# A change to a kernel

A Trainium2 kernel in Tile for eight cores. Each change is traced through the code before it is run; then its result is given, and at the end why.

## The inputs

From the reference program:

~~~python
kernel_name = 'mk_adaln_d1_jaxref_r4_11f3d8'
~~~

The reference program's inputs, by name, type and shape, before any split over the cores:

~~~text
L0_attn_hidden_states: bfloat16 [4, 1024, 512]
L0_attn_q_w: bfloat16 [512, 512]
L0_attn_q_b: bfloat16 [512]
L0_attn_k_w: bfloat16 [32, 512]
L0_attn_k_b: bfloat16 [32]
L0_attn_v_w: bfloat16 [32, 512]
L0_attn_v_b: bfloat16 [32]
L0_attn_o_w: bfloat16 [512, 512]
L0_attn_o_b: bfloat16 [512]
L0_ffn_SU_ug: bfloat16 [512]
L0_ffn_SU_dp: bfloat16 [2048]
L0_ffn_Wscale_ug: bfloat16 [4096]
L0_ffn_Wscale_dp: bfloat16 [512]
L0_ffn_W_up: bfloat16 [2048, 512]
L0_ffn_W_gate: bfloat16 [2048, 512]
L0_ffn_W_down: bfloat16 [512, 2048]
L0_c: bfloat16 [4, 512]
L0_wmod: bfloat16 [512, 3072]
~~~

## The kernel

This version passes the check below.

~~~python
import math
from contextlib import ExitStack
from itertools import chain, islice
import ml_dtypes
import numpy as np
import concourse.bass as bass
from concourse import mybir
from concourse.libnrt import ArmIdentity
from concourse.replica_groups import get_dma_mask_from_physical
BF = mybir.dt.bfloat16
F32 = mybir.dt.float32
AF = mybir.ActivationFunctionType
OP = mybir.AluOpType
AX = mybir.AxisListType
def input_shard_spec():
    ab = ("core_a", "core_b")
    abh = ("core_a", "core_b", "hbm")
    return {
        "L0_attn_hidden_states": (ab, None, None),
        "L0_wmod": (None, abh),
        "L0_ffn_W_up": (abh, None),
        "L0_ffn_W_gate": (abh, None),
        "L0_ffn_W_down": (abh, None),
    }
def _had(n):
    h = np.array([[1.0]])
    while h.shape[0] < n:
        h = np.block([[h, h], [h, -h]])
    return h
def _consts():
    ident = np.eye(128)
    h128 = _had(128)
    a4 = np.zeros((128, 128))
    h4 = _had(4)
    for i in range(32):
        for c in range(4):
            for c2 in range(4):
                a4[i * 4 + c, c2 * 32 + i] = h4[c, c2]
    a16 = np.zeros((128, 128))
    h16 = _had(16)
    for d in range(8):
        for c in range(16):
            for c2 in range(16):
                a16[d * 16 + c, c2 * 8 + d] = h16[c, c2]
    k = np.arange(128)
    tri = (k[:, None] <= k[None, :]).astype(np.float64)
    return np.concatenate([ident, h128, a4, a16, tri], axis=1).astype(ml_dtypes.bfloat16)
def _flags():
    f = np.zeros((2, 128, 4))
    for p in range(2):
        for s in range(4):
            f[p, :, s] = 1.0 if (s % 2 == 1) == (p == 0) else 0.0
    return f.astype(ml_dtypes.bfloat16)
PLACE = {ArmIdentity(k, n=128).logical: ArmIdentity(k, n=128).pa for k in range(128)}
def _route(arm, rank):
    to = PLACE[arm.logical - arm.logical % 8 + rank]
    return to, get_dma_mask_from_physical(arm.pa.phys, to.phys)
def _arrivals(arm):
    first = arm.logical - arm.logical % 8
    return sum(bin(get_dma_mask_from_physical(PLACE[first + r].phys, PLACE[first].phys)).count("1") for r in range(1, 8))
RC_MIN, RC_MAX = 1e-30, 1e20
OWN = ([0, 3, 4, 7], [1, 2, 5, 6])
def kernel(tc, ins, outs):
    nc = tc.nc
    x_in = ins["L0_attn_hidden_states"]
    out = outs[0]
    pid = nc.partition_id()
    par = pid % 2
    cst_d = nc.inline_tensor(_consts(), name="cst_tab")
    flg_d = nc.inline_tensor(_flags(), name="flg_tab")
    with (
        ExitStack() as stack,
        tc.sbuf_pool(name="w", bufs=1) as P,
        tc.sbuf_pool(name="work", bufs=2) as W,
        tc.psum_pool(name="pS", bufs=2) as PS,
        tc.psum_pool(name="pA", bufs=1) as PA,
        tc.psum_pool(name="pM", bufs=3) as PM,
    ):
        slow = []
        def mm(name, dtype=F32, shape=None):
            if slow:
                return PS.tile(shape or [128, 512], dtype, name=name, tag="ps")
            return PM.tile(shape or [128, 512], dtype, name=name, tag="mm")
        cst = P.tile([128, 640], BF, name="cst")
        ident = cst[:, 0:128]
        h128 = cst[:, 128:256]
        a4 = cst[:, 256:384]
        a16 = cst[:, 384:512]
        tri = cst[:, 512:640]
        crow = P.tile([4, 512], BF, name="crow")
        wm = P.tile([128, 4, 384], BF, name="wm")
        xo = P.tile([128, 4, 512], BF, name="xo")
        kvw = P.tile([64, 512], BF, name="kvw")
        qw = P.tile([128, 4, 512], BF, name="qw", tag="t4")
        NR = 65
        rows = P.tile([NR, 128], BF, name="rows")
        vbr = P.tile([1, 32], BF, name="vbr")
        flg = P.tile([128, 4], BF, name="flg")
        raw = P.tile([128, 3, 8, 128], BF, name="raw", tag="t6")
        ow = P.tile([128, 4, 512], BF, name="ow")
        modx = P.tile([128, 8, 8], F32, name="modx")
        wug = [P.tile([128, 8, 2, 4, 128], BF, name=f"wug{h}") for h in range(2)]
        wdn = P.tile([128, 8, 16, 64], BF, name="wdn")
        gat = [P.tile([128, 8, 512], BF, name=f"gat{s}") for s in range(3)]
        gat3 = [P.tile([128, 8, 256], BF, name=f"gat3{c}") for c in range(2)]
        kTt = [P.tile([128, 512], BF, name=f"kT{t}") for t in range(2)]
        vxt = [P.tile([128, 4, 33], BF, name=f"vx{t}") for t in range(2)]
        cc = stack.enter_context(tc.collective(
            replica_groups=[list(range(8))],
            shared_outs=[modx[:], wug[0][:], wug[1][:], wdn[:], kTt[1][:], vxt[1][:]]
            + [g[:] for g in gat + gat3], sems=10))
        stack.enter_context(tc.manual_schedule(engines={
            mybir.EngineType.PE, mybir.EngineType.Activation, mybir.EngineType.DVE,
            mybir.EngineType.Pool, mybir.EngineType.SP}))
        def raw_src(n):
            return ins[n][:, :].flatten().rearrange("(g q p) -> q g p", q=128, p=128)
        for i, w in enumerate(("L0_ffn_W_up", "L0_ffn_W_gate")):
            nc.scalar.dma_start(out=raw[:, i, 0:4, :], in_=raw_src(w)[:, 0:4, :])
        rowsu = P.tile([4, 128], BF, name="rowsu")
        nc.gpsimd.dma_start(out=rowsu[:], in_=ins["L0_ffn_SU_ug"].rearrange("(c p) -> c p", p=128))
        ones = P.tile([128, 128], BF, name="ones")
        nc.vector.memset(ones[:], 1.0)
        warm = P.tile([128, 8], F32, name="warm")
        nc.scalar.activation(warm[:], ones[:, 0:8], AF.Tanh)
        mine_mod = P.tile([128, 8, 8], F32, name="mine_mod")
        nc.vector.memset(mine_mod[:], 0.0)
        vm = P.tile([128, 4, 33], BF, name="vm")
        nc.vector.memset(vxt[0][:, :, 32:33], 1.0)
        mhalf = P.tile([128, 4], F32, name="mhalf")
        nc.vector.memset(mhalf[:], -0.5)
        own_t = [par, 3 - par, par + 4, 7 - par]
        nc.sync.dma_start(out=crow[:], in_=ins["L0_c"][:, :])
        nc.sync.dma_start(out=cst[:], in_=cst_d[:, :])
        for s in range(4):
            nc.sync.dma_start(out=xo[:, s, :], in_=x_in[0, bass.ds(own_t[s] * 128, 128), :])
        nc.sync.dma_start(out=wm[:], in_=ins["L0_wmod"].rearrange("(k p) n -> p k n", p=128))
        nc.sync.dma_start(out=qw[:], in_=ins["L0_attn_q_w"].rearrange("(k p) n -> p k n", p=128))
        nc.sync.dma_start(out=kvw[0:32, :], in_=ins["L0_attn_k_w"][:, :])
        nc.sync.dma_start(out=kvw[32:64, :], in_=ins["L0_attn_v_w"][:, :])
        r0 = 0
        for n, k in (("L0_attn_q_b", 4), ("L0_ffn_SU_ug", 4), ("L0_ffn_SU_dp", 16), ("L0_attn_o_b", 4),
                     ("L0_ffn_Wscale_dp", 4), ("L0_ffn_Wscale_ug", 32)):
            q = nc.sync if k == 32 or n == "L0_ffn_SU_dp" else nc.gpsimd
            q.dma_start(out=rows[r0:r0 + k, :], in_=ins[n].rearrange("(c p) -> c p", p=128))
            r0 += k
        kb_row = ins["L0_attn_k_b"].rearrange("(o n) -> o n", o=1)
        nc.gpsimd.dma_start(out=rows[64:65, :].rearrange("o (g n) -> o g n", g=4),
                            in_=kb_row.unsqueeze(1).to_broadcast([1, 4, 32]))
        nc.sync.dma_start(out=vbr[:], in_=ins["L0_attn_v_b"].rearrange("(o n) -> o n", o=1))
        nc.sync.dma_start(out=ow[:], in_=ins["L0_attn_o_w"].rearrange("(k p) n -> p k n", p=128))
        nc.sync.dma_start(out=flg[:], in_=flg_d[bass.ds(par, 1), :, :].rearrange("o p f -> p (o f)"))
        class LN:
            def __init__(self, n):
                self.n = n
                self.mv = W.tile([128, 4, 2], F32, name="mv", bufs=3)
                self.rs = W.tile([128, 4], F32, name="rs", bufs=3)
                self.nm = W.tile([128, 4], F32, name="nm", bufs=3)
            def stat(self, i, src):
                st = W.tile([128, 6], F32, name="st", bufs=4)
                nc.vector.bn_stats(st[:], src)
                nc.vector.bn_aggr(self.mv[:, i, :], st[:])
            def root(self, a, b):
                ve = W.tile([128, 4], F32, name="ve", bufs=3)
                nc.vector.tensor_scalar(ve[:, a:b], self.mv[:, a:b, 1], 1e-5, 0.0, OP.add, OP.add)
                nc.gpsimd.tensor_tensor(out=self.rs[:, a:b], in0=ve[:, a:b], in1=mhalf[:, a:b], op=OP.pow)
            def neg(self, a, b):
                nc.vector.scalar_tensor_tensor(self.nm[:, a:b], self.mv[:, a:b, 0], -1.0, self.rs[:, a:b],
                                               OP.mult, OP.mult)
            def act(self, i, dst, src):
                nc.scalar.activation(dst, src, AF.Identity, bias=self.nm[:, i:i + 1], scale=self.rs[:, i:i + 1])
            def pool(self, i, dst, src):
                nc.gpsimd.tensor_scalar(dst, src, self.mv[:, i, 0:1], self.rs[:, i:i + 1], OP.subtract, OP.mult)
            def dve(self, i, dst, src):
                nc.vector.tensor_scalar(dst, src, self.mv[:, i, 0:1], self.rs[:, i:i + 1], OP.subtract, OP.mult)
        def heat(n):
            dum = mm("dum")
            for _ in range(n):
                nc.tensor.matmul(dum[:], ones[:], cst[:, 0:512], start=True, stop=True)
        mine_dn = P.tile([128, 16, 64], BF, name="mine_dn")
        mine_ug = [P.tile([128, 2, 4, 128], BF, name=f"mine_ug{h}") for h in range(2)]
        def send_ug(h):
            inc = cc.remote_dma_broadcast_einops(
                wug[h][:].rearrange("p r a c n -> p r (a c n)"), mine_ug[h][:].rearrange("p a c n -> p (a c n)"),
                remote_sem=cc.sems[1 + h], repeat="R p f -> S p R f")
            cc.wait_inc(cc.sems[1 + h], inc, acquire=[wug[h][:]])
        def ug_first(h, p1):
            for i in range(2):
                for g in range(4):
                    nc.tensor.matmul(p1[i][:, g, :], raw[:, i, 4 * h + g, :], a4, start=True, stop=True)
        def ug_copy(p1):
            s1s = []
            for i in range(2):
                s1 = W.tile([128, 4, 4, 32], BF, name="s1")
                nc.scalar.copy(s1[:].rearrange("p c g i -> p g c i"), p1[i].rearrange("p g (c i) -> p g c i", c=4))
                s1s.append(s1)
            return s1s
        def prep_ug(h):
            p1 = [mm("p1", shape=[128, 4, 128])[:] for _ in range(2)]
            ug_first(h, p1)
            yield
            s1s = ug_copy(p1)
            yield
            for i in range(2):
                p2 = mm("p2", shape=[128, 4, 128])
                nc.tensor.matmul(p2[:], h128, s1s[i][:], start=True, stop=True)
                nc.vector.tensor_tensor(out=mine_ug[h][:, i, :, :], in0=p2[:],
                                        in1=sus[:, 0:4].unsqueeze(2).to_broadcast([128, 4, 128]), op=OP.mult)
                if i == 0:
                    yield
            send_ug(h)
            yield
        def prep_dn():
            s1s = []
            for g4 in range(2):
                p1 = mm("p1", shape=[128, 4, 128])
                for g in range(4):
                    nc.tensor.matmul(p1[:, g, :], raw[:, 2, 4 * g4 + g, :], a16, start=True, stop=True)
                s1 = W.tile([128, 4, 128], BF, name="s1")
                nc.vector.tensor_copy(out=s1[:], in_=p1[:])
                s1s.append(s1)
                yield
            for g4 in range(2):
                p3 = mm("p3", shape=[128, 4, 16, 8])
                nc.tensor.matmul(p3[:], h128, s1s[g4][:], start=True, stop=True)
                nc.vector.tensor_tensor(
                    out=mine_dn[:].rearrange("p c (g d) -> p g c d", d=8)[:, 4 * g4:4 * g4 + 4, :, :],
                    in0=p3[:],
                    in1=sus[:, 4:20].unsqueeze(1).unsqueeze(3).to_broadcast([128, 4, 16, 8]), op=OP.mult)
                if g4 == 0:
                    yield
            inc = cc.remote_dma_broadcast_einops(
                wdn[:].rearrange("p r c n -> p r (c n)"), mine_dn[:].rearrange("p c n -> p (c n)"),
                remote_sem=cc.sems[3], repeat="R p f -> S p R f")
            cc.wait_inc(cc.sems[3], inc, acquire=[wdn[:]])
            yield
        qT = P.tile([128, 4, 512], BF, name="qT")
        def xn_t(ss, pts=None):
            pts = pts or [PS.tile([128, 2, 512], BF, name="pth", tag="ps") for _ in range(2)]
            for s in ss:
                for c in range(4):
                    nc.tensor.transpose(pts[c // 2][:, c % 2, 128 * s:128 * s + 128],
                                        xn[:, s, 128 * c:128 * c + 128], ident)
            return pts
        def h_evac(pts, act, c0, c1):
            for ch in range(4):
                dst, src = hT[:, ch, c0:c1], pts[ch // 2][:, ch % 2, c0:c1]
                if (ch < 2) == act:
                    if act:
                        nc.scalar.activation(dst, src, AF.Identity, bias=modc[:, SA + ch:SA + ch + 1],
                                             scale=modc[:, CA + ch:CA + ch + 1])
                    else:
                        nc.vector.tensor_scalar(dst, src, modc[:, CA + ch:CA + ch + 1],
                                                modc[:, SA + ch:SA + ch + 1], OP.mult, OP.add)
        def k_proj():
            pkk = PA.tile([128, 512], F32, name="pkk", tag="pa")
            for c0 in (0, 256):
                cs = slice(c0, c0 + 256)
                for k in range(4):
                    nc.tensor.matmul(pkk[:, cs], kwT[:, k, :, :], hT[:, k, cs], start=(k == 0), stop=(k == 3))
                nc.vector.tensor_scalar(kTt[0][:, cs], pkk[:, cs], cols[:, KB:KB + 1], 0.0, OP.add, OP.add)
                yield
        def to_sibling(sem, pairs):
            for arm in tc.SwitchCoreId([mybir.EngineType.Pool], n=128):
                to, mask = _route(arm, arm.logical % 8 ^ 1)
                for d, a in pairs:
                    cc.remote_dma(d, a, remote_sem=cc.sems[sem], pid=to.pnc, routing_id=to.rid, dma_engine_mask=mask)
                inc = len(pairs) * bin(mask).count("1")
            return inc
        def v_proj():
            pv = mm("pv", shape=[128, 4, 32])
            for s in range(4):
                for k in range(4):
                    nc.tensor.matmul(pv[:, s, :], hT[:, k, 128 * s:128 * s + 128], vwT[:, k, :],
                                     start=(k == 0), stop=(k == 3))
            nc.vector.tensor_tensor(out=vxt[0][:, :, 0:32], in0=pv[:],
                                    in1=vbb[:].unsqueeze(1).to_broadcast([128, 4, 32]), op=OP.add)
        def q_slot(s, share):
            c0 = 128 * s
            pqs = [mm("pq", shape=[128, 2, 128]) for _ in range(2)]
            for f in range(4):
                for k in range(4):
                    nc.tensor.matmul(pqs[f % 2][:, f // 2, :], qwT[:, k, 128 * f:128 * f + 128], hT[:, k, c0:c0 + 128],
                                     start=(k == 0), stop=(k == 3))
            for f in range(4):
                dst, src = qT[:, f, c0:c0 + 128], pqs[f % 2][:, f // 2, :]
                if share and f % 2 == 0:
                    nc.scalar.activation(dst, src, AF.Identity, bias=cols[:, f:f + 1], scale=1.0)
                else:
                    nc.vector.tensor_scalar(dst, src, cols[:, f:f + 1], 0.0, OP.add, OP.add)
        def q_two():
            for f in range(4):
                pq = mm("pq", shape=[128, 256])
                for k in range(4):
                    nc.tensor.matmul(pq[:], qwT[:, k, 128 * f:128 * f + 128], hT[:, k, 256:512],
                                     start=(k == 0), stop=(k == 3))
                nc.vector.tensor_scalar(qT[:, f, 256:512], pq[:], cols[:, f:f + 1], 0.0, OP.add, OP.add)
                yield
        gob = P.tile([128, 512], BF, name="gob")
        gb = P.tile([128, 512], F32, name="gb")
        woT = P.tile([128, 4, 512], BF, name="woT", tag="t4")
        xr = P.tile([128, 4, 512], BF, name="xr")
        def row_bcast(e, dst):
            dgs = []
            for o in range(4):
                dg = W.tile([128, 128], BF, name="dg", bufs=4)
                nc.gpsimd.tensor_scalar(dg[:], ident, brow[:, e, o:o + 1], 0.0, OP.mult, OP.add)
                dgs.append(dg)
            yield
            pb = mm("pb")
            for o in range(4):
                nc.tensor.matmul(pb[:, 128 * o:128 * o + 128], ones[:], dgs[o][:], start=True, stop=True)
            nc.vector.tensor_copy(out=dst[:], in_=pb[:])
            yield
        def xr_steps():
            for s in range(4):
                nc.gpsimd.tensor_tensor(out=xr[:, s, :], in0=xo[:, s, :], in1=gob[:], op=OP.add)
                yield
        def wo_steps():
            for o in range(4):
                nc.gpsimd.tensor_scalar(ow[:, o, :], ow[:, o, :], gates[:, 0, o:o + 1], 0.0, OP.mult, OP.add)
            yield
            for k in range(4):
                pt = mm("pto", BF, [128, 1024])
                for o in range(4):
                    nc.tensor.transpose(pt[:, 128 * o:128 * o + 128], ow[:, o, 128 * k:128 * k + 128], ident)
                nc.vector.tensor_copy(out=woT[:, k, :], in_=pt[:, 0:512])
                yield
        gates = P.tile([128, 2, 4], F32, name="gates")
        sgh = P.tile([128, 16], F32, name="sgh")
        wprod = P.tile([128, 16], F32, name="wprod")
        brow = P.tile([128, 2, 4], F32, name="brow")
        modc = P.tile([128, 24], F32, name="modc")
        SA, CA, GA, SB, CB, GB = (4 * v for v in range(6))
        QB, SUG, SDP, OB, WSD, WSU, WSG, KB = 0, 4, 8, 24, 28, 32, 48, 64
        pcT = mm("pcT", BF, [128, 4, 4])
        for k in range(4):
            nc.tensor.transpose(pcT[:, k, :], crow[:, 128 * k:128 * k + 128], ident[0:4, 0:4])
        cth = P.tile([128, 4, 4], F32, name="cth")
        nc.scalar.activation(cth[:], pcT[:], AF.Tanh, scale=0.5)
        csT = P.tile([128, 4, 4, 2], BF, name="csT")
        nc.vector.scalar_tensor_tensor(csT[:], cth[:].unsqueeze(3).to_broadcast([128, 4, 4, 2]), 1.0,
                                       pcT[:].unsqueeze(3).to_broadcast([128, 4, 4, 2]), OP.add, OP.mult)
        heat(3)
        pe1 = PS.tile([128, 2, 4, 128], F32, name="pe1", tag="ps")
        ug_first(0, [pe1[:, i, :, :] for i in range(2)])
        s1s = ug_copy([pe1[:, i, :, :] for i in range(2)])
        heat(1)
        psu = PA.tile([128, 4], BF, name="psu", tag="pa")
        nc.tensor.transpose(psu[:], rowsu[:], ident[0:4, 0:4])
        sug = P.tile([128, 4], F32, name="sug")
        nc.scalar.activation(sug[:], psu[:], AF.Copy, scale=1.0 / math.sqrt(512.0))
        pe2 = PS.tile([128, 2, 4, 128], F32, name="pe2", tag="ps")
        for i in range(2):
            nc.tensor.matmul(pe2[:, i, :, :], h128, s1s[i][:], start=True, stop=True)
        for i in range(2):
            for c in range(4):
                nc.scalar.activation(mine_ug[0][:, i, c, :], pe2[:, i, c, :], AF.Copy, scale=sug[:, c:c + 1])
        xn = P.tile([128, 4, 512], BF, name="xn", tag="t8a")
        hT = P.tile([128, 4, 512], BF, name="hT", tag="t8b")
        lo = LN(4)
        lo.stat(0, xo[:, 0, :])
        lo.stat(1, xo[:, 1, :])
        lo.root(0, 2)
        lo.stat(2, xo[:, 2, :])
        pmod = mm("pmod", shape=[128, 3, 8])
        for j in range(3):
            for k in range(4):
                nc.tensor.matmul(pmod[:, j, :], wm[:, k, 128 * j:128 * j + 128], csT[:, k, :, :],
                                 start=(k == 0), stop=(k == 3))
        lo.stat(3, xo[:, 3, :])
        nc.vector.tensor_scalar(mine_mod[:, :, 0:3], pmod[:].rearrange("p j s -> p s j"), 0.5, 0.0, OP.mult, OP.add)
        lo.root(2, 4)
        inc = cc.remote_dma_broadcast_einops(modx[:], mine_mod[:], remote_sem=cc.sems[0],
                                             rearrange="R p S f -> S p R f")
        cc.wait_inc(cc.sems[0], inc, acquire=[modx[:]])
        send_ug(0)
        lo.dve(0, xn[:, 0, :], xo[:, 0, :])
        lo.dve(1, xn[:, 1, :], xo[:, 1, :])
        lo.dve(2, xn[:, 2, :], xo[:, 2, :])
        lo.dve(3, xn[:, 3, :], xo[:, 3, :])
        qwT = P.tile([128, 4, 512], BF, name="qwT")
        kwT = P.tile([128, 4, 4, 32], BF, name="kwT")
        vwT = P.tile([128, 4, 32], BF, name="vwT")
        def qw_t(k, act):
            pt = mm("ptq", BF, [128, 1024])
            for o in range(4):
                nc.tensor.transpose(pt[:, 128 * o:128 * o + 128], qw[:, o, 128 * k:128 * k + 128], ident)
            if act:
                nc.scalar.copy(qwT[:, k, :], pt[:, 0:512])
            else:
                nc.vector.tensor_copy(out=qwT[:, k, :], in_=pt[:, 0:512])
        heat(3)
        prow = mm("prow", BF, [128, 1024])
        nc.tensor.transpose(prow[:, 0:NR], rows[:], ident[0:NR, 0:NR])
        cols = P.tile([128, NR], F32, name="cols")
        pvb = PA.tile([128, 32], F32, name="pvb", tag="pa")
        nc.tensor.matmul(pvb[:], ones[0:1, :], vbr[:], start=True, stop=True)
        vbb = P.tile([128, 32], F32, name="vbb")
        nc.vector.tensor_copy(out=cols[:], in_=prow[:, 0:NR])
        nc.vector.tensor_copy(out=vbb[:], in_=pvb[:])
        qw_t(0, True)
        pts = xn_t(range(0, 2))
        qw_t(1, True)
        pk = mm("pk", BF, [128, 1024])
        for k in range(4):
            nc.tensor.transpose(pk[:, 64 * k:64 * k + 64], kvw[:, 128 * k:128 * k + 128], ident[0:64, 0:64])
        pkv = pk[:, 0:256].rearrange("p (k t f) -> p k t f", k=4, t=2)
        nc.scalar.copy(kwT[:], pkv[:, :, 0, :].unsqueeze(2).to_broadcast([128, 4, 4, 32]))
        nc.scalar.copy(vwT[:], pkv[:, :, 1, :])
        xn_t(range(2, 4), pts)
        nc.vector.tensor_copy(out=modc[:].rearrange("p (r j) -> p r j", j=3), in_=modx[:, :, 0:3])
        for v in (CA, CB):
            nc.vector.tensor_scalar(modc[:, v:v + 4], modc[:, v:v + 4], 1.0, 0.0, OP.add, OP.add)
        sus = P.tile([128, 20], F32, name="sus")
        nc.vector.tensor_scalar(sus[:, 0:4], cols[:, SUG:SUG + 4], 1.0 / math.sqrt(512.0), 0.0, OP.mult, OP.add)
        nc.vector.tensor_scalar(sus[:, 4:20], cols[:, SDP:SDP + 16], 1.0 / math.sqrt(2048.0), 0.0, OP.mult, OP.add)
        for c in (0, 256):
            h_evac(pts, True, c, c + 256)
            h_evac(pts, False, c, c + 256)
        qw_t(2, False)
        qw_t(3, False)
        kp = k_proj()
        next(kp)
        G = nc.gpsimd
        for e, v in enumerate((GA, GB)):
            sg = W.tile([128, 4], F32, name="sg4")
            G.tensor_scalar(sg[:], modc[:, v:v + 4], 0.0, 0.0, OP.is_ge, OP.add)
            mg = W.tile([128, 4], F32, name="mg4")
            G.tensor_scalar(mg[:], modc[:, v:v + 4], 0.25, 0.0, OP.max, OP.add)
            ml = W.tile([128, 4], F32, name="ml4")
            G.tensor_scalar(ml[:], modc[:, v:v + 4], -0.25, 0.0, OP.min, OP.add)
            G.tensor_tensor(out=mg[:], in0=mg[:], in1=ml[:], op=OP.subtract)
            G.tensor_tensor(out=mg[:], in0=mg[:], in1=sg[:], op=OP.mult)
            G.tensor_tensor(out=gates[:, e, :], in0=mg[:], in1=ml[:], op=OP.add)
        G.tensor_tensor(out=brow[:, 0, :], in0=gates[:, 0, :], in1=cols[:, OB:OB + 4], op=OP.mult)
        G.tensor_tensor(out=brow[:, 1, :], in0=gates[:, 1, :], in1=cols[:, WSD:WSD + 4], op=OP.mult)
        ug1, pdn, wo = prep_ug(1), prep_dn(), wo_steps()
        ro, rb, xrs = row_bcast(0, gob), row_bcast(1, gb), xr_steps()
        next(ro)
        q_slot(0, True)
        next(kp)
        cc.wait_inc(cc.sems[8], to_sibling(8, [(kTt[1][:], kTt[0][:])]), acquire=[kTt[1][:]])
        next(wo)
        v_proj()
        cc.wait_inc(cc.sems[9], to_sibling(9, [(vxt[1][:], vxt[0][:])]), acquire=[vxt[1][:]])
        q2 = q_two()
        qTs = P.tile([128, 4, 384], BF, name="qTs")
        def swap(a, b):
            for h in (0, 64):
                nc.sync.dma_start(out=qTs[h:h + 64, :, a - 128:b - 128], in_=qT[64 - h:128 - h, :, a:b])
            yield
        def q_one():
            q_slot(1, False)
            yield from swap(128, 256)
            for i, w in enumerate(("L0_ffn_W_up", "L0_ffn_W_gate")):
                nc.sync.dma_start(out=raw[:, i, 4:8, :], in_=raw_src(w)[:, 4:8, :])
            nc.sync.dma_start(out=raw[:, 2, :, :], in_=raw_src("L0_ffn_W_down"))
            yield
        def vms():
            nc.gpsimd.tensor_tensor(out=vm[:], in0=vxt[1][:],
                                    in1=flg[:].unsqueeze(2).to_broadcast([128, 4, 33]), op=OP.mult)
            nc.vector.tensor_scalar(sgh[:], cols[:, WSG:WSG + 16], 0.5, 0.0, OP.mult, OP.add)
            nc.vector.tensor_tensor(out=wprod[:], in0=sgh[:], in1=cols[:, WSU:WSU + 16], op=OP.mult)
            yield
        scale = 1.0 / math.sqrt(32.0)
        t8a = P.tile([128, 2, 4, 512], BF, name="t8a", tag="t8a")
        attn = t8a[:, 0, :, :]
        xn2 = t8a[:, 1, :, :]
        x1 = P.tile([128, 4, 512], BF, name="x1")
        units = [(0, gp, kind, 0) for kind in "ot" for gp in range(2)]
        for s in range(1, 4):
            for gp in range(2):
                units += [(s, gp, "o", s), (s, gp, "t", s)] + [(s, gp, w, j) for j in range(s) for w in "ot"]
        n = len(units)
        avs = {3: [0, 1], 4: [2, 3]}
        for i in range(4, n, 2):
            avs[i + 2] = [i + 1, i]
        avo = [e for i in sorted(avs) for e in avs[i]]
        avpos = {}
        for s in range(4):
            for gp in range(2):
                es = [e for e in avo if units[e][:2] == (s, gp)]
                for e in es:
                    avpos[e] = (e == es[0], e == es[-1])
        ps_of, pt_of, pa_of = {}, {}, {}
        rcs = P.tile([128, 8, 8, 1], F32, name="rcs")
        def qk4(a):
            for i in (a, a + 1):
                ps_of[i] = PS.tile([128, 2, 4, 128], F32, name="ps", tag="ps")
            for i in (a, a + 1):
                s, gp, kind, j = units[i]
                t, kc = int(kind == "t"), 128 * j
                for u in range(2):
                    if s == 0 or i == a:
                        r, q = 64 * gp + 32 * u, qT[:, :, 128 * s:128 * s + 128]
                    else:
                        r, q = 64 * (1 - gp) + 32 * u, qTs[:, :, 128 * (s - 1):128 * s]
                    nc.tensor.matmul(ps_of[i][:, u, :, :], kTt[t][r:r + 32, kc:kc + 128], q[r:r + 32],
                                     start=True, stop=True)
        def ex(i):
            s, gp, kind, j = units[i]
            pT = W.tile([128, 8, 128], BF, name="pT", bufs=7)
            nc.scalar.activation(pT[:], ps_of.pop(i)[:].rearrange("p u f q -> p (u f) q"), AF.Exp, scale=scale)
            if kind == "o" and j == s:
                nc.gpsimd.affine_select(out=pT[:], in_=pT[:], pattern=[[0, 8], [1, 128]], compare_op=OP.is_ge,
                                        fill=0.0, base=0, channel_multiplier=-1)
            pt_of[i] = pT
        def av(i):
            s, gp, kind, j = units[i]
            first, last = avpos[i]
            if first:
                if (s, gp) == (0, 1):
                    pa_of[s, gp] = mm("pa2", shape=[128, 8, 33])
                else:
                    pa_of[s, gp] = PA.tile([128, 8, 33], F32, name="pa", tag="pa")
            pa, pT = pa_of[s, gp], pt_of.pop(i)
            v = vxt[0][:, j, :] if kind == "o" else (vm[:, j, :] if j == s else vxt[1][:, j, :])
            for e in range(8):
                nc.tensor.matmul(pa[:, e, :], pT[:, e, :], v, start=(first and e == 0), stop=(last and e == 7),
                                 skip_group_check=True)
            if last:
                rc = rcs[:, 2 * s + gp, :, :]
                nc.vector.reciprocal(rc, pa[:, :, 32:33])
                for u in range(2):
                    nc.vector.tensor_tensor(
                        out=attn[:, s, :].rearrange("p (f g d) -> p g f d", g=4, d=32)[:, 2 * gp + u],
                        in0=pa[:, 4 * u:4 * u + 4, 0:32],
                        in1=rc[:, 4 * u:4 * u + 4, :].to_broadcast([128, 4, 32]), op=OP.mult)
        good = P.tile([1, 1], mybir.dt.int32, name="good")
        def range_check():
            ge = P.tile([128, 64], F32, name="ge")
            rcf = rcs[:].rearrange("p a b o -> p (a b o)")
            nc.vector.tensor_scalar(ge[:], rcf, RC_MIN, 0.0, OP.is_ge, OP.add)
            nc.vector.scalar_tensor_tensor(ge[:], rcf, RC_MAX, ge[:], OP.is_le, OP.mult)
            cnt = P.tile([128, 1], F32, name="cnt")
            nc.vector.tensor_reduce(out=cnt[:], in_=ge[:], axis=AX.X, op=OP.add)
            cntb = P.tile([128, 1], BF, name="cntb")
            nc.vector.tensor_copy(out=cntb[:], in_=cnt[:])
            yield
            pc = mm("pc")
            nc.tensor.matmul(pc[0:1, 0:1], cntb[:], ones[:, 0:1], start=True, stop=True)
            nc.vector.tensor_copy(out=good[:], in_=pc[0:1, 0:1])
            yield
        def slow_attention():
            cau = P.tile([128, 128], F32, name="cau")
            nc.gpsimd.tensor_scalar(cau[:], ones[:], 0.0, 0.0, OP.mult, OP.add)
            nc.gpsimd.affine_select(out=cau[:], in_=cau[:], pattern=[[-1, 128]], compare_op=OP.is_ge, fill=-1e30,
                                    base=0, channel_multiplier=1)
            flb = P.tile([128, 4], F32, name="flb")
            nc.vector.tensor_scalar(flb[:], flg[:], -1.0, 1e30, OP.add, OP.mult)
            for s in range(4):
                n = 128 * (s + 1)
                for h in range(16):
                    f, r = h // 4, 32 * (h % 4)
                    sc = P.tile([128, 2, 512], F32, name="sc", tag="t6")
                    for t in range(2):
                        px = mm("px")
                        nc.tensor.matmul(px[:, 0:n], qT[r:r + 32, f, 128 * s:128 * s + 128],
                                         kTt[t][r:r + 32, 0:n], start=True, stop=True)
                        if s:
                            nc.vector.tensor_copy(out=sc[:, t, 0:n - 128], in_=px[:, 0:n - 128])
                        if t == 0:
                            nc.vector.tensor_tensor(out=sc[:, 0, n - 128:n], in0=px[:, n - 128:n], in1=cau[:], op=OP.add)
                        else:
                            nc.vector.tensor_scalar(sc[:, 1, n - 128:n], px[:, n - 128:n], flb[:, s:s + 1], 0.0,
                                                    OP.add, OP.add)
                    mx = W.tile([128, 1], F32, name="mx")
                    nc.vector.tensor_reduce(out=mx[:], in_=sc[:, :, 0:n], axis=AX.XY, op=OP.max)
                    nc.vector.tensor_scalar(mx[:], mx[:], -scale, 0.0, OP.mult, OP.add)
                    pq = W.tile([128, 2, 512], BF, name="pq2", bufs=1)
                    nc.scalar.activation(pq[:, :, 0:n], sc[:, :, 0:n], AF.Exp, bias=mx[:], scale=scale)
                    pt = mm("ptx", BF, [128, 8, 128])
                    for j in range(s + 1):
                        for t in range(2):
                            nc.tensor.transpose(pt[:, 4 * t + j, :], pq[:, t, 128 * j:128 * j + 128], ident)
                    pT = W.tile([128, 8, 128], BF, name="pT", bufs=7)
                    for t in range(2):
                        nc.vector.tensor_copy(out=pT[:, 4 * t:4 * t + s + 1, :], in_=pt[:, 4 * t:4 * t + s + 1, :])
                    pa = mm("pax")
                    for j in range(s + 1):
                        for t in range(2):
                            nc.tensor.matmul(pa[:, 0:33], pT[:, 4 * t + j, :], vxt[t][:, j, :],
                                             start=(j == 0 and t == 0), stop=(j == s and t == 1))
                    rx = W.tile([128, 1], F32, name="rx")
                    nc.vector.reciprocal(rx[:], pa[:, 32:33])
                    nc.vector.tensor_scalar(attn[:, s, 32 * h:32 * h + 32], pa[:, 0:32], rx[:], 0.0, OP.mult, OP.add)
        h2Ta = P.tile([128, 2, 4, 256], BF, name="h2Ta")
        def o_steps(s):
            pt = mm("pta", BF, [128, 1024])
            for k in range(4):
                nc.tensor.transpose(pt[:, 128 * k:128 * k + 128], attn[:, s, 128 * k:128 * k + 128], ident)
            aT = W.tile([128, 4, 128], BF, name="aT")
            nc.vector.tensor_copy(out=aT[:].rearrange("p k q -> p (k q)"), in_=pt[:, 0:512])
            yield
            po = mm("po")
            for k in range(4):
                nc.tensor.matmul(po[:], aT[:, k, :], woT[:, k, :], start=(k == 0), stop=(k == 3))
            nc.vector.tensor_tensor(out=x1[:, s, :], in0=po[:], in1=xr[:, s, :], op=OP.add)
            l = LN(1)
            l.stat(0, x1[:, s, :])
            l.root(0, 1)
            yield
            l.dve(0, xn2[:, s, :], x1[:, s, :])
            yield
            pt = mm("pt2", BF, [128, 4, 128])
            for k in range(4):
                nc.tensor.transpose(pt[:, k, :], xn2[:, s, 128 * k:128 * k + 128], ident)
            yield
            for k in range(4):
                nc.vector.tensor_scalar(h2Ta[:, s // 2, k, 128 * (s % 2):128 * (s % 2) + 128], pt[:, k, :],
                                        modc[:, CB + k:CB + k + 1], modc[:, SB + k:SB + k + 1], OP.mult, OP.add)
            yield
        gTa_of, late = [], []
        def gta(half, m, c0, c1):
            if not gTa_of:
                gTa_of.append(P.tile([128, 2, 16, 256], BF, name="gTa"))
            return gTa_of[0][:, half, m, c0:c1]
        def up_steps(half, c0=0, c1=256, ms=range(16)):
            n = c1 - c0
            for mi in ms:
                r, hf = mi % 8, mi // 8
                m = 2 * r + hf
                if late and mi % 5 < 2:
                    pf = PS.tile([128, 2, n], F32, name="pfs", tag="ps")
                else:
                    pf = mm("pf", shape=[128, 2, n])
                for a in (1, 0):
                    for k in range(4):
                        nc.tensor.matmul(pf[:, a, :], wug[hf][:, r, a, k, :], h2Ta[:, half, k, c0:c1],
                                         start=(k == 0), stop=(k == 3))
                th = W.tile([128, n], F32, name="th", bufs=3)
                nc.scalar.activation(th[:], pf[:, 1, :], AF.Tanh, scale=sgh[:, m:m + 1])
                z = W.tile([128, n], BF, name="z", bufs=3)
                nc.vector.scalar_tensor_tensor(z[:], th[:], 1.0, pf[:, 1, :], OP.add, OP.mult)
                nc.vector.scalar_tensor_tensor(gta(half, m, c0, c1), pf[:, 0, :], wprod[:, m:m + 1], z[:],
                                               OP.mult, OP.mult)
                yield
        pd_of = {}
        def down(s):
            if not slow:
                pd_of[s] = mm("pd") if s else PA.tile([128, 512], F32, name="pd0", tag="pa")
            for c in range(16):
                nc.tensor.matmul(pd_of[s][:], gta(s // 2, c, 128 * (s % 2), 128 * (s % 2) + 128), wdn[:, :, c, :],
                                 start=(c == 0), stop=(c == 15))
        def final(s):
            fin = gat[s][:, 0, :]
            nc.vector.tensor_tensor(out=fin, in0=pd_of[s][:], in1=gb[:], op=OP.mult)
            nc.vector.tensor_tensor(out=fin, in0=fin, in1=x1[:, s, :], op=OP.add)
        def store(dst, s, a, b):
            for p in range(2):
                t = OWN[p][s]
                nc.sync.dma_start(
                    out=out[:, 128 * t:128 * t + 128, a:b].rearrange("b p d -> p b d"),
                    in_=dst[:].rearrange("q (b t) d -> q t b d", t=2)[:, p, :, :])
        def gather(sem, parts):
            for arm in tc.SwitchCoreId([mybir.EngineType.Pool, mybir.EngineType.SP], n=128):
                rank = arm.logical % 8
                if rank:
                    to, mask = _route(arm, 0)
                    for dst, *_ in parts:
                        cc.remote_dma(dst[:, rank, :], dst[:, 0, :], remote_sem=cc.sems[sem], pid=to.pnc,
                                      routing_id=to.rid, dma_engine_mask=mask)
                else:
                    cc.wait_inc(cc.sems[sem], len(parts) * _arrivals(arm), acquire=[p[0][:, 1:8, :] for p in parts])
                    for part in parts:
                        store(*part)
        osteps = [o_steps(s) for s in range(4)]
        ups = chain(up_steps(0, 0, 128), up_steps(0, 128, 256), up_steps(1, 0, 128))
        o = osteps
        vmg = vms()
        q1, sw = q_one(), swap(256, 512)
        def hot(k):
            while True:
                heat(k)
                yield
        hs = hot(2)
        plan = {
            0: [q1, q1, ro], 1: [q2, wo], 2: [q2, wo, vmg], 3: [q2, xrs], 4: [q2, sw, wo], 5: [wo, ug1],
            6: [o[0], ug1], 7: [o[0], hs], 8: [ug1, hs], 10: [o[0], ug1], 11: [o[0], o[0], xrs],
            15: [xrs], 16: [o[1]], 17: [o[1]], 20: [o[1]], 21: [o[1], o[1], xrs], 22: [pdn], 23: [pdn],
            24: [pdn], 25: [o[2]], 26: [pdn], 27: [o[2]], 30: [o[2]], 31: [o[2], o[2]], 33: [rb], 35: [rb],
        }
        RATE = {i: 2.4 for i in range(12, n, 2)}
        done = 0
        def fill(rate):
            nonlocal done
            fill.acc += rate
            while fill.acc >= 1:
                done += next(ups, 1) is None
                fill.acc -= 1
        fill.acc = 0.0
        qk4(0)
        for i in range(0, n, 2):
            ex(i)
            ex(i + 1)
            for e in avs.get(i, []):
                av(e)
            for g in plan.get(i, []):
                next(g, None)
            fill(RATE.get(i, 0))
            if i + 2 < n:
                qk4(i + 2)
            for e in avs.get(i + 1, []):
                av(e)
            for g in plan.get(i + 1, []):
                next(g, None)
        for e in avs[n]:
            av(e)
        while done < 32:
            fill(1)
        late.append(True)
        rchk = range_check()
        E = mybir.EngineType
        branchers = (E.PE, E.Activation, E.DVE, E.Pool)
        o3 = osteps[3]
        next(rchk)
        fill(3)
        next(o3)
        down(0)
        next(rchk)
        next(o3)
        fill(2)
        next(o3)
        fill(3)
        next(o3)
        next(o3)
        down(1)
        final(0)
        fast = done - 32
        ok = nc.values_load(good[0:1, 0:1], engines=branchers, min_val=0, max_val=8192,
                            skip_runtime_bounds_check_because="a count of at most 8192 rows; only compared, not an offset")
        with tc.If(ok < 8192, preferred_fallthrough_block=True):
            slow.append(True)
            slow_attention()
            for s in range(4):
                for _ in o_steps(s):
                    pass
            for _ in chain(up_steps(0), islice(up_steps(1, 0, 128), fast)):
                pass
            down(0)
            down(1)
            final(0)
            slow.clear()
        final(1)
        gather(4, [(gat[0], 0, 0, 512), (gat[1], 1, 0, 512)])
        for _ in ups:
            pass
        down(2)
        final(2)
        gather(5, [(gat[2], 2, 0, 512)])
        for _ in up_steps(1, 128, 256):
            pass
        for h in range(2):
            pd = PS.tile([128, 256], F32, name="pdh", tag="ps")
            for c in range(16):
                nc.tensor.matmul(pd[:], gta(1, c, 128, 256), wdn[:, 4 * h:4 * h + 4, c, :],
                                 start=(c == 0), stop=(c == 15))
            fin = gat3[h][:, 0, :]
            nc.vector.tensor_tensor(out=fin, in0=pd[:], in1=gb[:, 256 * h:256 * h + 256], op=OP.mult)
            nc.vector.tensor_tensor(out=fin, in0=fin, in1=x1[:, 3, 256 * h:256 * h + 256], op=OP.add)
            gather(6 + h, [(gat3[h], 3, 256 * h, 256 * h + 256)])
~~~

## The check

Each version is built for the chip and then run in the instruction-level simulator with its race detector on. The run must end, and the outputs must be finite and agree with the reference within bounds. A version can fail by a data race, a semaphore race, a deadlock, NaN or inf, wrong values, a read of memory that it has not written, or a refusal by the build. The simulator fills memory that was never written with NaN and refuses most reads of bytes that still belong to an earlier tile. Tile gives a tile its slot at its first write; tiles of one tag take their slots in the order in which the code first writes them, while other ready work may be reordered; a deadlock over slots is found when the kernel is built.

## Change 1, to the kernel above

~~~diff
--- before.py
+++ after.py
@@ -78,8 +78,6 @@
     ):
         slow = []
         def mm(name, dtype=F32, shape=None):
-            if slow:
-                return PS.tile(shape or [128, 512], dtype, name=name, tag="ps")
             return PM.tile(shape or [128, 512], dtype, name=name, tag="mm")
         cst = P.tile([128, 640], BF, name="cst")
         ident = cst[:, 0:128]
@@ -216,7 +214,7 @@
                 for g in range(4):
                     nc.tensor.matmul(p1[:, g, :], raw[:, 2, 4 * g4 + g, :], a16, start=True, stop=True)
                 s1 = W.tile([128, 4, 128], BF, name="s1")
-                nc.vector.tensor_copy(out=s1[:], in_=p1[:])
+                nc.scalar.copy(s1[:], p1[:])
                 s1s.append(s1)
                 yield
             for g4 in range(2):
@@ -277,11 +275,11 @@
         def q_slot(s, share):
             c0 = 128 * s
             pqs = [mm("pq", shape=[128, 2, 128]) for _ in range(2)]
-            for f in range(4):
+            for f in (0, 2, 1, 3):
                 for k in range(4):
                     nc.tensor.matmul(pqs[f % 2][:, f // 2, :], qwT[:, k, 128 * f:128 * f + 128], hT[:, k, c0:c0 + 128],
                                      start=(k == 0), stop=(k == 3))
-            for f in range(4):
+            for f in (0, 2, 1, 3):
                 dst, src = qT[:, f, c0:c0 + 128], pqs[f % 2][:, f // 2, :]
                 if share and f % 2 == 0:
                     nc.scalar.activation(dst, src, AF.Identity, bias=cols[:, f:f + 1], scale=1.0)
@@ -400,7 +398,7 @@
         nc.vector.tensor_copy(out=vbb[:], in_=pvb[:])
         qw_t(0, True)
         pts = xn_t(range(0, 2))
-        qw_t(1, True)
+        qw_t(1, False)
         pk = mm("pk", BF, [128, 1024])
         for k in range(4):
             nc.tensor.transpose(pk[:, 64 * k:64 * k + 64], kvw[:, 128 * k:128 * k + 128], ident[0:64, 0:64])
@@ -446,7 +444,7 @@
         q2 = q_two()
         qTs = P.tile([128, 4, 384], BF, name="qTs")
         def swap(a, b):
-            for h in (0, 64):
+            for h in (64, 0):
                 nc.sync.dma_start(out=qTs[h:h + 64, :, a - 128:b - 128], in_=qT[64 - h:128 - h, :, a:b])
             yield
         def q_one():
@@ -590,7 +588,10 @@
             for k in range(4):
                 nc.tensor.transpose(pt[:, 128 * k:128 * k + 128], attn[:, s, 128 * k:128 * k + 128], ident)
             aT = W.tile([128, 4, 128], BF, name="aT")
-            nc.vector.tensor_copy(out=aT[:].rearrange("p k q -> p (k q)"), in_=pt[:, 0:512])
+            if s in (1, 2) and not slow:
+                nc.scalar.copy(aT[:].rearrange("p k q -> p (k q)"), pt[:, 0:512])
+            else:
+                nc.vector.tensor_copy(out=aT[:].rearrange("p k q -> p (k q)"), in_=pt[:, 0:512])
             yield
             po = mm("po")
             for k in range(4):
@@ -600,7 +601,7 @@
             l.stat(0, x1[:, s, :])
             l.root(0, 1)
             yield
-            l.dve(0, xn2[:, s, :], x1[:, s, :])
+            (l.pool if s in (1, 2) and not slow else l.dve)(0, xn2[:, s, :], x1[:, s, :])
             yield
             pt = mm("pt2", BF, [128, 4, 128])
             for k in range(4):
@@ -620,7 +621,7 @@
             for mi in ms:
                 r, hf = mi % 8, mi // 8
                 m = 2 * r + hf
-                if late and mi % 5 < 2:
+                if late and not slow and mi % 5 < 2:
                     pf = PS.tile([128, 2, n], F32, name="pfs", tag="ps")
                 else:
                     pf = mm("pf", shape=[128, 2, n])
@@ -634,11 +635,14 @@
                 nc.vector.scalar_tensor_tensor(z[:], th[:], 1.0, pf[:, 1, :], OP.add, OP.mult)
                 nc.vector.scalar_tensor_tensor(gta(half, m, c0, c1), pf[:, 0, :], wprod[:, m:m + 1], z[:],
                                                OP.mult, OP.mult)
-                yield
+                yield n // 128
         pd_of = {}
         def down(s):
             if not slow:
-                pd_of[s] = mm("pd") if s else PA.tile([128, 512], F32, name="pd0", tag="pa")
+                if s == 1:
+                    pd_of[s] = PS.tile([128, 512], F32, name="pd1", tag="ps")
+                else:
+                    pd_of[s] = mm("pd") if s else PA.tile([128, 512], F32, name="pd0", tag="pa")
             for c in range(16):
                 nc.tensor.matmul(pd_of[s][:], gta(s // 2, c, 128 * (s % 2), 128 * (s % 2) + 128), wdn[:, :, c, :],
                                  start=(c == 0), stop=(c == 15))
@@ -665,7 +669,8 @@
                     for part in parts:
                         store(*part)
         osteps = [o_steps(s) for s in range(4)]
-        ups = chain(up_steps(0, 0, 128), up_steps(0, 128, 256), up_steps(1, 0, 128))
+        ups = chain(up_steps(0, 0, 128, range(8)), up_steps(0, 0, 256, range(8, 16)),
+                    up_steps(0, 128, 256, range(8)), up_steps(1, 0, 128))
         o = osteps
         vmg = vms()
         q1, sw = q_one(), swap(256, 512)
@@ -675,10 +680,10 @@
                 yield
         hs = hot(2)
         plan = {
-            0: [q1, q1, ro], 1: [q2, wo], 2: [q2, wo, vmg], 3: [q2, xrs], 4: [q2, sw, wo], 5: [wo, ug1],
-            6: [o[0], ug1], 7: [o[0], hs], 8: [ug1, hs], 10: [o[0], ug1], 11: [o[0], o[0], xrs],
-            15: [xrs], 16: [o[1]], 17: [o[1]], 20: [o[1]], 21: [o[1], o[1], xrs], 22: [pdn], 23: [pdn],
-            24: [pdn], 25: [o[2]], 26: [pdn], 27: [o[2]], 30: [o[2]], 31: [o[2], o[2]], 33: [rb], 35: [rb],
+            0: [q1, q1, ro], 1: [q2, wo], 2: [q2, wo, vmg], 3: [q2, xrs], 4: [q2, sw, wo], 5: [wo],
+            6: [o[0]], 7: [o[0], ug1], 8: [ug1, hs], 9: [ug1], 10: [o[0], ug1], 11: [o[0], o[0], xrs],
+            15: [xrs], 16: [o[1]], 17: [o[1]], 18: [o[1]], 20: [pdn], 21: [o[1], o[1], xrs], 22: [pdn],
+            24: [pdn], 25: [o[2]], 26: [pdn], 27: [o[2]], 28: [o[2]], 30: [rb], 31: [o[2], o[2]], 34: [rb],
         }
         RATE = {i: 2.4 for i in range(12, n, 2)}
         done = 0
@@ -686,8 +691,9 @@
             nonlocal done
             fill.acc += rate
             while fill.acc >= 1:
-                done += next(ups, 1) is None
-                fill.acc -= 1
+                w = next(ups, 0)
+                done += w
+                fill.acc -= w or 1
         fill.acc = 0.0
         qk4(0)
         for i in range(0, n, 2):
@@ -719,13 +725,12 @@
         down(0)
         next(rchk)
         next(o3)
-        fill(2)
+        fill(1)
         next(o3)
-        fill(3)
+        fill(4)
         next(o3)
         next(o3)
         down(1)
-        final(0)
         fast = done - 32
         ok = nc.values_load(good[0:1, 0:1], engines=branchers, min_val=0, max_val=8192,
                             skip_runtime_bounds_check_because="a count of at most 8192 rows; only compared, not an offset")
@@ -739,8 +744,8 @@
                 pass
             down(0)
             down(1)
-            final(0)
             slow.clear()
+        final(0)
         final(1)
         gather(4, [(gat[0], 0, 0, 512), (gat[1], 1, 0, 512)])
         for _ in ups:
~~~

### Trace

1. The diff, in order.
 - `mm` loses its `if slow:` branch: slow-path PSUM tiles now come from pool PM, tag "mm" (3 slots of one bank), not PS tag "ps" (2 slots of two banks).
 - `prep_dn`: the p1 to s1 copy moves from DVE to ScalarE.
 - `q_slot`: f order becomes 0, 2, 1, 3 over two PSUM tiles.
 - `qw_t(1, False)`: the copy moves to DVE.
 - `swap`: the halves are issued 64 then 0.
 - `o_steps`: for s 1, 2 outside the slow path, the aT copy is on ScalarE and xn2 on Pool.
 - `up_steps`: PS only if `late and not slow`; yields `n // 128`.
 - `down`: pd for s=1 goes to PS.
 - `ups`: four chained parts, one of 256 columns.
 - `plan`: ug1, pdn, o[1], o[2], rb and hs move.
 - `fill`: weighted count; tail fills become 1 and 4.
 - `final(0)`: once, after the If.

2. PSUM space. PS 2×2 banks, PA 1, PM 3×1: eight banks. `pd1` [128,512] F32 is 2 KiB and fits a PS slot. No pool grows.

3. Slow path in PM. Is a PM slot held across the If? pd0 is in PA and pd1 in PS, and each `pf` is used up before its yield. `slow_attention` takes px twice, ptx and pax, each read before the next trip; `o_steps` takes pta, po, pt2 in turn. Three slots suffice. With `late and not slow`, nothing in the branch allocates "ps", so pd1 keeping a PS slot blocks nobody there.

4. `final(0)` moved. It reads `pd_of[0]`, `gb` and `x1[:, 0, :]`. In the branch, `down(0)` rewrites pd_of[0] and `o_steps(0)` rewrites x1 beforehand; without the branch the earlier `down(0)` values stand. PA has one slot, and no later code allocates tag "pa" after `down(0)`. gb is written by rb's second step, now plan 34. Closed by those lines.

5. Engine moves. `nc.scalar.copy(s1[:], p1[:])` and the aT copy read PSUM into SBUF on ScalarE, which may read PSUM. `l.pool` reads x1, mv and rs and writes xn2, all SBUF, so Pool touches no PSUM. The `qw_t(1, False)` form is the one k=2 and 3 already use. The Pool write is followed by TensorE transposes of a tracked tile, so Tile inserts the wait.

6. `q_slot`. pqs[0] receives f=0, whose four matmuls finish before f=2 starts in the same bank. The Trainium skill's PSUM page says `first_mm` clears bits, not data, over the bank; the f=0 group is already complete, so its sums stay. The `swap` halves write disjoint partitions 64:128 and 0:64, and qT columns are written before either.

7. Plan counts. ug1 needs four steps: 7, 8, 9, 10. Its first holds two PM slots until plan 8, where ug1 precedes hs; the av calls between use PA, since pa2 was finished at avs 4. pdn: 20, 22, 24, 26, four. wo: the early `next(wo)` plus 1, 2, 4, 5, five. xrs: 3, 11, 15, 21. o[0]: 6, 7, 10, 11, 11. o[1]: 16, 17, 18, 21, 21. o[2]: 25, 27, 28, 31, 31. Every generator completes. The s1 tag (2 slots): ug1's pair is consumed by plan 10, before pdn at 20.

8. `ups` weights. 8×1 + 8×2 + 8×1 = 32, then 16 of the last part, so `fast = done - 32` still counts steps of `up_steps(1, 0, 128)`. A weight of 2 can leave acc at -1 or so; the next `fill(1)` merely does less, and `while done < 32` still progresses. `wprod`, `sgh` and wug[1] are traced earlier: vmg at plan 2, `send_ug(1)` at plan 10.

9. Question: is h2Ta written before the 256-column part reads it? The part `up_steps(0, 0, 256, range(8, 16))` reads `h2Ta[:, half, k, c0:c1]`, half 0, columns 0:256. Columns 0:128 come from o[0]'s fifth step (plan 11). Columns 128:256 come from o[1]'s fifth step, `h2Ta[:, s // 2, k, 128 * (s % 2):...]`, which is the second o[1] of plan 21.
 Units: 4 + 8 + 12 + 16 = 40, so n = 40 and RATE is 2.4 at 12, 14, 16, ...
 - i=12: acc 2.4, two narrow steps, acc 0.4, done 2.
 - i=14: acc 2.8, two, acc 0.8, done 4.
 - i=16: acc 3.2, three, acc 0.2, done 7.
 - i=18: acc 2.6. The first step is mi=7, w=1, acc 1.6, done 8. The loop test `fill.acc >= 1` holds, so the next step is mi=8 of the wide part, w=2, acc -0.4, done 10.
 - i=20: acc about 2.0, another wide step (mi=9).
 Rounding does not decide the i=18 trip: 1.6 is far from 1.

10. What o[1] has done at i=18. `plan.get(18)` runs just before the fill: `18: [o[1]]`, its third step, which only writes xn2. The transposes into pt2 and the h2Ta evacuation are both at plan 21, three units later in the code. So the four `matmul(pf[:, a, :], wug..., h2Ta[:, 0, k, 0:256])` for a=1 and a=0 are traced before any write of h2Ta[:, 0, :, 128:256].

11. Can an ordering rescue it? Dependencies follow traced order: the later evacuation is a write after this read, so Tile makes that write wait for the matmuls rather than the reverse. `manual_schedule` also keeps TensorE's order. h2Ta is a `P.tile` with its own tag, whose slot was taken at o[0]'s evacuation; nobody earlier has written columns 128:256 of half 0, and the slow path's writes come far later. The part `up_steps(0, 128, 256, range(8))` comes after eight wide steps: the steps at i=18 and 20 (two) leave the rest beyond plan 21, so it is safe. Only mi=8 and mi=9 read too early. Before the change the first sixteen steps were all narrow, and cumulative 2.4×5 = 12 at i=20 stayed inside them.

12. Weighing. Slots, banks and operand legality close. The certain fault is in step 9: on every schedule TensorE reads 128 h2Ta columns never written, which hold the NaN fill. NaN through pf, z and gTa would follow, but the read of unwritten memory comes first. Forecast: failure as a read of never-written memory, with NaN as the next likeliest report.

Verdict before the run: it reads memory that it has not written, or goes out of bounds (chance of passing: 4 in 100).

### Result

The version read memory that it had not written, or went out of bounds.

~~~text
concourse.bass_interp.WorkerFailure: Worker process crashed during simulation: 2 (exit code 1), 6 (exit code 1), 7 (exit code 1), 8 (exit code 1)
Worker 2 raised RuntimeError: Attempt to read data for sbuf tensor h2Ta_706 (id: 85) accessed memory that's partially uninitialized
(The other workers' errors are in this exception's `raised`, and on stderr.)
~~~

## Trying a fix

Steps 9 and 10 found this fault: the message's h2Ta_706 is the tile whose columns 128:256 of half 0 the wide part of `ups` reads at i=18, before plan 21 writes them. A repair must let no wide step run before i=22.

~~~diff
--- before.py
+++ after.py
@@ -670,6 +670,6 @@
                         store(*part)
         osteps = [o_steps(s) for s in range(4)]
-        ups = chain(up_steps(0, 0, 128, range(8)), up_steps(0, 0, 256, range(8, 16)),
-                    up_steps(0, 128, 256, range(8)), up_steps(1, 0, 128))
+        ups = chain(up_steps(0, 0, 128, range(12)), up_steps(0, 0, 256, range(12, 16)),
+                    up_steps(0, 128, 256, range(12)), up_steps(1, 0, 128))
         o = osteps
         vmg = vms()
~~~

Five fills through i=20 add 12.0, and a thirteenth step needs 13, so rounding cannot bring a wide step before i=22, after plan 21. The weights stay 12 + 8 + 12 = 32, so `fast` keeps its meaning, and each m is still covered once per column half. No tile grows. Steps mi=8 to 11 read wug[1], sent at plan 10. The remaining risk is a second fault in the moved PSUM tiles or engine changes, hidden until now. Chance of passing: 86 in 100.

The patched version passed the check.

The pass confirms that holding the wide part back until i=22 removes the read, which cures the fault; the patched version was not run on a chip. It gives up mi=8 to 11 of the eight wide steps. "A repair must let no wide step run before i=22" is too strong: finishing `o[1]` before the fill at i=18 would also serve, and `plan` is the place. Neither the new 12/4 split's other effects nor the other hunks were tested alone.

## Why change 1 failed

The deciding rule follows from Tile's tracking in code order: a read coded before its write is not made to wait for it; the later write waits for the read.

Before the change the narrow order protected these lines: the first sixteen steps read columns 0:128, and the seventeenth, the first on columns 128:256, came at i=26.

By the code a chip would also compute columns 128:256 of two `gTa` blocks (mi=8 and mi=9) from bytes that the kernel had not yet written (not run).

The trace in hindsight. The forecast was right, and steps 9 and 10 decided it.

Step 7, "Every generator completes", is false for `hs`: `hot` is `while True`. The finite generators listed there do get all their steps. Step 1 lists `hs` among the plan entries that move, but the diff only drops its call at 7 and keeps the one at 8. Step 10, "the four `matmul(...)` for a=1 and a=0", undercounts: four k times two a is eight per mi, sixteen over both.

Step 11's remark that `manual_schedule` keeps TensorE's order rests on unseen builder behaviour, but traced order carries the finding without it.

The patched version keeps the engine moves, `pd1` in PS, the moved `final(0)` and the changed `plan`, so those closed doubts hold under the check. No second fault showed.

To carry over. When a change widens the column range of interleaved steps or weights their budget, run the fill counter by hand to the first wide step and check that every producer of the added columns is coded before it.
